# A change to a kernel

A Trainium2 kernel in raw Bass. Each change is traced through the code before it is run; then its result is given, and at the end why.

## The kernel

This version passes the check below. Parts that the changes do not touch are left out, as marked.

~~~python
from contextlib import ExitStack
import concourse.bass as bass
from concourse import mybir
F32 = mybir.dt.float32
BF16 = mybir.dt.bfloat16
I32 = mybir.dt.int32
ALU = mybir.AluOpType
ACT = mybir.ActivationFunctionType
AX = mybir.AxisListType.X
P = 128
N = 3125
D = 256
NT = -(-N // P)
NP = NT * P
TAIL_ROWS = N - (NT - 1) * P
GT = 5
NG = NT // GT
# ... lines 18 to 20 left out
NH = 32
E1 = 50000
J1 = 14
NJ1 = 392
NB1 = NJ1 // J1
FULL1 = E1 // NJ1
REST1 = E1 - FULL1 * NJ1
E2 = 32768
J2 = 16
# ... lines 30 to 36 stand in the diff
        self.eng, self.sem, self.base, self.n, self.start = eng, sem, 0, 0, 0
    def inc(self, ins):
        ins.then_inc(self.sem, 1)
        self.n += 1
    def wait(self):
        if not (isinstance(self.base, int) and self.base + self.n == 0):
            self.eng.wait_ge(self.sem, self.base + self.n)
    def seq(self, ins):
        self.inc(ins)
        self.wait()
    def at(self, i, per):
        if isinstance(i, int) and i == 0:
            self.start = self.base + self.n
        self.base, self.n, self.per = self.start + i * per, 0, per
    def end(self, trips):
        assert self.n == self.per, f"passes count {self.n}, said {self.per}"
        self.base, self.n = self.start + trips * self.per, 0
def loop(eng, trips, body):
    body(0)
    if trips > 1:
        with eng.Fori(1, trips) as i:
            body(i)
def zero(i):
    return isinstance(i, int) and i == 0
def row(tile, t):
    return tile[:, bass.ds(t, 1), :].rearrange("p a d -> p (a d)")
def table_rows(tab):
    return tab.rearrange("(t p) f -> p t f", p=P)
def kernel_body(nc, x, src, dst, edge_weight, g0_w1, g0_w2, g0_gamma, g0_beta, f0_wgat,
# ... lines 66 to 68 left out
    top = ExitStack()
    v, a = nc.vector, nc.scalar
    count = [0]
    def dram(name, shape, dt=F32):
        return nc.dram_tensor(name, shape, dt, kind="Internal").ap()
    def phase():
        ctx = ExitStack()
# ... lines 76 to 82 left out
        def sb(name, shape, dt=F32):
            return ctx.enter_context(nc.sbuf_tensor(name + tag, shape, dt))
        def ps(name, shape, dt=F32):
            return ctx.enter_context(nc.psum_tensor(name + tag, shape, dt))
        def sem(name):
            own_sems.append(nc.alloc_semaphore(name=name + tag))
            return own_sems[-1]
        return ctx, sb, ps, sem
    def keep_sb(ctx, name, shape, dt=F32):
        return ctx.enter_context(nc.sbuf_tensor(name, shape, dt))
    ticks = {}
    def hold(eng, sem, value):
        if isinstance(value, int):
            eng.wait_ge(sem, value)
        else:
            name = str(eng.engine)
            if name not in ticks:
                ticks[name] = top.enter_context(nc.semaphore("tick_" + name.split(".")[-1]))
# ... lines 101 to 106 stand in the diff
        iota_free = keep_sb(top, "iota_free", [P, P])
        iota_part = keep_sb(top, "iota_part", [P, 1])
# ... lines 109 to 131 stand in the diff
        by_dst_tab = dram("by_dst_tab", [P * NJ2, 2], I32)
        key_tab = [dram("key_tab0", [P * NJ1]), dram("key_tab1", [P * NJ2])]
# ... lines 134 to 138 left out
        def start_phase():
            ctx, sb, ps, sem = phase()
            with ctx:
                ii = sb("ii", [P, P], I32)
                ip = sb("ip", [P, 1], I32)
                iotas, made, cleared, x_in = sem("iotas"), sem("made"), sem("cleared"), sem("x_in")
                with nc.Block() as block:
                    @block.gpsimd
                    def _(pool):
                        nc.gpsimd.iota(ii[:, :], pattern=[[1, P]], base=0, channel_multiplier=0).then_inc(iotas, 1)
                        nc.gpsimd.iota(ip[:, :], pattern=[[0, 1]], base=0, channel_multiplier=1).then_inc(iotas, 1)
                    @block.sync
                    def _(sp):
                        sp.dma_start(X[:, 0:NT - 1, :], table_rows(x[0:(NT - 1) * P, :])).then_inc(x_in, 16)
                        sp.wait_ge(cleared, 1)
                        sp.dma_start(X[0:TAIL_ROWS, NT - 1, :], x[(NT - 1) * P:N, :]).then_inc(x_in, 16)
                        sp.wait_ge(x_in, 32)
# ... lines 156 to 166 left out
        def norm_phase(table=None, rows_keep=None, cols_keep=None, project=None):
# ... lines 168 to 174 left out
                stored, copied, group_free = sem("stored"), sem("copied"), sem("group_free")
                if turn:
                    turned, columns = sem("turned"), sem("columns")
# ... lines 178 to 334 left out
                psI, psT = ps("psI", [P, 512]), ps("psTot", [P, 512])
                tot, scan, t1 = sb("tot", [P, NH]), sb("scan", [P, NH]), sb("t1", [P, NH])
                summed, chain = sem("summed"), sem("chain")
                with nc.Block() as block:
                    @block.tensor
                    def _(pe):
                        nc.tensor.matmul(psI[:, 0:NH], upper[:, :], counts[:, :], start=True, stop=True)
                        nc.tensor.matmul(psT[:, 0:NH], ones[:, :], counts[:, :], start=True, stop=True).then_inc(summed, 1)
# ... lines 343 to 370 left out
                    def _(sp):
                        sp.wait_ge(cleared, 1)
                        for tile, dr in ((src1, src), (dst1, dst)):
                            sp.dma_start(tile[0:FULL1, :], dr[0:FULL1 * NJ1].rearrange("(p j) -> p j", j=NJ1)).then_inc(e_in, 16)
                            sp.dma_start(tile[FULL1:FULL1 + 1, 0:REST1], dr[FULL1 * NJ1:E1].unsqueeze(0)).then_inc(e_in, 16)
                        sp.dma_start(nexti[0:FULL1, :], dst.rearrange("(e o) -> e o", o=1)[NJ1:(FULL1 * NJ1 + 1):NJ1, :], allow_slow_non_contiguous=True).then_inc(e_in, 16)
# ... lines 377 to 489 left out
                        psH, psL = ps("psH", [P, 2, 512]), ps("psL", [P, 2, 512])
# ... lines 491 to 623 left out
        def reload_phase(table, NJ, fields, keep, pen, cont):
            ctx, sb, ps, sem = phase()
            with ctx:
                W = table.shape[1]
                rows_in = sb("rows_in", [P, NJ, W], I32)
# ... lines 629 to 631 left out
                with nc.Block() as block:
                    @block.sync
                    def _(sp):
                        grid = table.rearrange("(p j) w -> p j w", j=NJ)
                        sp.dma_start(rows_in[:, :, :], grid).then_inc(r_in, 16)
                        sp.wait_ge(cleared, 1)
                        sp.dma_start(nexti[0:P - 1, :], grid[1:P, 0, 0:1], allow_slow_non_contiguous=True).then_inc(r_in, 16)
                    @block.vector
                    def _(dve):
                        c = Count(dve, chain)
                        c.seq(v.memset(nexti[:, :], -2))
                        dve.sem_inc(cleared, 1)
# ... lines 644 to 649 left out
                        c.wait()
                        run_flags(dve, c, keyf, nextf, NJ, keep, penx, cont, tmp)
# ... lines 652 to 683 stand in the diff
                    @block.vector
                    def _(dve):
                        c = Count(dve, chain)
# ... lines 687 to 698 stand in the diff
                                for j in range(J1):
                                    hold(dve, scaled, b * J1 + j + 1)
                                    prev = carry[:, :] if j == 0 else G[:, s, j - 1, :]
# ... lines 702 to 721 stand in the diff
            with ctx:
                own = sb("own", [P, NT, D])
                HW = NP // 8
# ... lines 725 to 731 left out
                psA, psT = ps("psA", [P, 2, 512]), ps("psT", [P, 2, 512])
                ps1 = ps("ps1", [P, 2, 512])
                h_in, own_in, chain, signed = sem("h_in"), sem("own_in"), sem("chain"), sem("signed")
                hots, tailed, added, turned, columns = sem("hots"), sem("tailed"), sem("added"), sem("turned"), sem("columns")
# ... lines 736 to 751 left out
                    def _(pool):
                        for t in range(NT):
                            pool.indirect_dma_start(out=own[:, t, :], out_offset=None, in_=sum_tab,
                                                    in_offset=bass.IndirectOffsetOnAxis(ap=end0[:, t:t + 1], axis=0)).then_inc(own_in, 16)
# ... lines 756 to 857 left out
        def merge_phase(H, F, tails, cont, endrow, table, agg, self_score=None, self_rows=None, eps=None):
            W, C = 2 * H + F, F // H
# ... lines 860 to 877 left out
                    def _(sp):
                        sp.wait_ge(z_ready, 1)
                        sp.dma_start(table[table.shape[0] - 1:table.shape[0], :], zrow[:, :]).then_inc(z_stored, 16)
                    @block.gpsimd
                    def _(pool):
                        pool.wait_ge(z_stored, 16)
                        for t in range(NT):
                            pool.indirect_dma_start(out=own[:, t, :], out_offset=None, in_=table,
                                                    in_offset=bass.IndirectOffsetOnAxis(ap=endrow[:, t:t + 1], axis=0)).then_inc(own_in, 16)
# ... lines 887 to 989 left out
        def gat_phase(HG, self_score, agg):
            H, F, W = 4, 16, 24
# ... lines 992 to 1015 left out
            with ctx:
                hs, hd = sb("hs", [P, 2, J2, W]), sb("hd", [P, 2, J2, W])
                iS = sb("iS", [P, 2, 2, J2], I32)
                feat, score = sb("feat", [P, F, NJ2]), sb("score", [P, H, NJ2])
                M, AE = sb("M", [P, H, NJ2 + 1]), sb("AE", [P, 2, H, NJ2])
                ST = sb("ST", [P, NJ2, W])
                got = [sem("got0"), sem("got1")]
                staged, spread, args, exps, states, stored, chain = (sem(n) for n in ("staged", "spread", "args", "exps", "states", "stored", "chain"))
# ... lines 1024 to 1071 left out
                    def _(act):
                        act.wait_ge(args, 1)
                        flat = AE[:, :, :, :].rearrange("p n h j -> p (n h j)")
                        a.activation(flat, flat, ACT.Exp).then_inc(exps, 1)
                    @block.sync
                    def _(sp):
                        sp.wait_ge(states, 1)
                        sp.dma_start(gat_tab[0:E2, :].rearrange("(p j) w -> p j w", j=NJ2), ST[:, :, :]).then_inc(stored, 16)
                        sp.wait_ge(stored, 16)
                merge_phase(H, F, ST[:, NJ2 - 1, :], cont2, end2, gat_tab, agg, self_score[:, :, :], HG, 1e-16)
        def router_phase(agg, SC):
            F = 16
            ctx, sb, ps, sem = phase()
            with ctx:
# ... lines 1086 to 1088 left out
                with nc.Block() as block:
                    @block.sync
                    def _(sp):
                        for n, dr in enumerate((f0_bgat, f0_lng, f0_lnb)):
                            sp.dma_start(prm[:, n, :], dr.partition_broadcast(P)).then_inc(prm_in, 16)
                    @block.vector
                    def _(dve):
# ... lines 1096 to 1106 left out
                        dve.sem_inc(vars_, 1)
# ... lines 1108 to 1112 left out
                        c.seq(v.tensor_reduce(SC[:, :, :], A.rearrange("p t (h e) -> p t e h", h=4), AX, ALU.add))
                        c.seq(v.tensor_scalar(SC[:, :, :], SC[:, :, :], 0.25, None, ALU.mult))
                    @block.scalar
# ... lines 1116 to 1127 stand in the diff
                    def _(dve):
                        c = Count(dve, chain)
                        over = lambda t: t.unsqueeze(2).broadcast_to([P, NT, E])
                        numbers = iota_free[:, 0:E].unsqueeze(1).broadcast_to([P, NT, E])
                        for n in range(2):
# ... lines 1133 to 1136 left out
                            c.seq(v.tensor_tensor(mask[n][:, :, :], t1[:, :, :], over(first[:, :]), ALU.is_equal))
                            if n == 0:
# ... lines 1139 to 1144 stand in the diff
                        c.seq(v.tensor_tensor(w[:, 1, :], w[:, 0, :], e2[:, :], ALU.mult))
                        for n in range(2):
                            c.seq(v.tensor_tensor(mask[n][:, :, :], mask[n][:, :, :], over(w[:, n, :]), ALU.mult))
                        c.seq(v.tensor_tensor(G[:, :, :].rearrange("p e t -> p t e"), mask[0][:, :, :], mask[1][:, :, :], ALU.add))
                    @block.scalar
# ... lines 1150 to 1174 stand in the diff
                        nc.tensor.transpose(psA[:, 0, 0:E * FC], b1r[:, :], ident[0:E * FC, 0:E * FC]).then_inc(b1_turned, 1)
                        pe.wait_ge(chain, 1)
                        def body(g):
                            for s in range(GT):
# ... lines 1179 to 1181 left out
                                nc.tensor.transpose(psG[0:E, s % 2, 0:P], gS[:, s, :], ident[:, :]).then_inc(turned, 1)
# ... lines 1183 to 1198 left out
                    def _(dve):
                        dve.wait_ge(b1_turned, 1)
                        v.tensor_copy(b1T[:, :], psA[:, 0, 0:E * FC]).then_inc(chain, 1)
                        dve.wait_ge(chain, 1)
                        def body(g):
                            if not zero(g):
                                hold(dve, turned, g * GT)
                            v.tensor_copy(gS[:, :, :], G[:, :, bass.ds(g * GT, GT)].rearrange("p e t -> p t e")).then_inc(gs, 1)
                            for s in range(GT):
# ... lines 1208 to 1219 stand in the diff
                with nc.Block() as block:
                    @block.sync
                    def _(sp):
                        def body(i):
                            for s in range(2):
                                if not zero(i):
                                    hold(sp, rows_out, NT * (2 * i + s - 1))
                                sp.dma_start(W1s[:, s, :, :], w1[bass.ds(2 * i + s, 1), :, :].rearrange("a (k p) f -> p (a k) f", p=P)).then_inc(w_in[s], 16)
                                sp.dma_start(W2s[:, s, :, :], w2[bass.ds(2 * i + s, 1), :, :].rearrange("a (c p) d -> p (a c) d", p=P)).then_inc(w_in[s], 16)
# ... lines 1229 to 1270 left out
                    def _(act):
                        def body(i, last):
                            for n in range(IT):
# ... lines 1274 to 1276 left out
                                for f in range(FC):
                                    hold(act, hidden, (i * IT + n) * FC + f + 1)
                                    a.activation(hT[:, n % 2, f, :].rearrange("p (a c) -> p a c", a=2), psH4[f % 2][:, :, 0:HN], func,
                                                 bias=b1T[:, bass.ds((2 * i + s) * FC + f, 1)]).then_inc(acted, 1)
                        passes(act, body)
                    @block.vector
                    def _(dve):
                        def body(i, last):
                            for n in range(IT):
                                s, g = n // NG, n % NG
                                for t in range(GT):
                                    hold(dve, rows_out, (i * IT + n) * GT + t + 1)
                                    o = acc[:, g * GT + t, :]
# ... lines 1290 to 1295 stand in the diff
            SCALE = DH ** -0.5
            ctx, sb, ps, sem = phase()
            with ctx:
                Q, KV = sb("Q", [P, 2, J1, D]), sb("KV", [P, 2, J1, 2 * D])
                iS = sb("iS", [P, 2, 2, J1], I32)
                S, pen, M = sb("S", [P, 2, H, J1 + 1]), sb("pen", [P, 2, H, J1 + 1]), sb("M", [P, 2, H, J1 + 1])
                AE, L = sb("AE", [P, 2, 2, H, J1 + 1]), sb("L", [P, 2, H, J1 + 1])
                ST = sb("ST", [P, 2, J1, W])
                tmp = sb("tmp", [P, 2, D])
                got, stored = [sem("got0"), sem("got1")], [sem("stored0"), sem("stored1")]
                staged, read, args, exps, states, chain = (sem(n) for n in ("staged", "read", "args", "exps", "states", "chain"))
# ... lines 1307 to 1388 left out
        def out_phase(agg, XNR):
            H, DH = 8, 32
# ... lines 1391 to 1398 left out
                    def _(sp):
                        sp.dma_start(wo[:, :, :], g1_wout.rearrange("(k p) n -> p k n", p=P)).then_inc(w_in, 16)
                        sp.dma_start(bo[:, :], g1_bout.partition_broadcast(P)).then_inc(w_in, 16)
# ... lines 1402 to 1447 left out
        def last_norm_phase(Y):
            ctx, sb, ps, sem = phase()
            with ctx:
# ... lines 1451 to 1453 left out
                with nc.Block() as block:
                    @block.sync
                    def _(sp):
                        sp.dma_start(gam[:, :], f1_gamma.partition_broadcast(P)).then_inc(p_in, 16)
                        sp.dma_start(bet[:, :], f1_beta.partition_broadcast(P)).then_inc(p_in, 16)
# ... lines 1459 to 1479 left out
                    def _(act):
                        act.wait_ge(stats, 1)
                        a.activation(sd[:, :], mv[:, :, 1], ACT.Sqrt, bias=eps_col[:, :]).then_inc(rooted, 1)
        def finish_phase(tile):
            ctx, sb, ps, sem = phase()
            with ctx:
                out_stored = sem("out_stored")
                with nc.Block() as block:
                    @block.sync
                    def _(sp):
                        sp.dma_start(table_rows(out[0:(NT - 1) * P, :]), tile[:, 0:NT - 1, :]).then_inc(out_stored, 16)
# ... lines 1491 to 1497 stand in the diff
            gnn0_phase()
        if LAST_PHASE >= 2:
            f_ctx = ExitStack()
# ... lines 1501 to 1506 stand in the diff
                with r_ctx:
                    HG = keep_sb(r_ctx, "HG", [P, NT, 24])
                    agg0 = keep_sb(r_ctx, "agg0", [P, NT, 16])
                    self_score = keep_sb(r_ctx, "self_score", [P, NT, 4])
                    SC0 = keep_sb(r_ctx, "SC0", [P, NT, 4])
                    norm_phase(cols_keep=XNT0, project=(f0_wgat, 16, None, HG))
# ... lines 1513 to 1522 stand in the diff
                norm_phase(rows_keep=XNR, project=(g1_wqkv, 3 * D, g1_bqkv, [(q_tab, 0, D), (kv_tab, D, 2 * D)]))
                attention_phase(tails)
                agg1 = keep_sb(x_ctx, "agg1", [P, NT, D])
                merge_phase(8, D, tails[:, :], cont1, end1, att_tab, agg1)
                out_phase(agg1, XNR)
# ... lines 1528 to 1542 stand in the diff
        'L0_ffn_W_gat', 'L0_ffn_att_src', 'L0_ffn_att_dst', 'L0_ffn_b_gat', 'L0_ffn_ln_gamma', 'L0_ffn_ln_beta',
        'L0_ffn_W1', 'L0_ffn_b1', 'L0_ffn_W2', 'L0_ffn_b2', 'L0_ffn_edge_index', 'L1_gnn_W_qkv', 'L1_gnn_b_qkv',
        'L1_gnn_W_out', 'L1_gnn_b_out', 'L1_ffn_gate_w', 'L1_ffn_gate_b', 'L1_ffn_w1', 'L1_ffn_b1', 'L1_ffn_w2',
        'L1_ffn_b2', 'L1_ffn_gamma', 'L1_ffn_beta']
def kernel(**inputs):
# ... lines 1548 to 1553 left out
    for name in _INS:
        arr = _np.ascontiguousarray(inputs[name])
        arrays[f"in_{name}_dram"] = arr
        args.append(nc.dram_tensor(f"in_{name}_dram", arr.shape, _mybir.dt.from_np(arr.dtype), kind="ExternalInput").ap())
# ... lines 1558 to 1561 left out
~~~

## The check

Each version is built for the chip and then run in the instruction-level simulator with its race detector on. The run must end, and the outputs must be finite and agree with the reference within bounds. A version can fail by a data race, a semaphore race, a deadlock, NaN or inf, wrong values, a read of memory that it has not written, or a refusal by the build. The simulator fills memory that was never written with NaN and refuses most reads of bytes that still belong to an earlier tile.

## Change 1, to the kernel above

~~~diff
--- before.py
+++ after.py
@@ -30,7 +30,7 @@
 NJ2 = E2 // P
 NB2 = NJ2 // J2
 PAD_DST = NH * P - 1
-assert NB1 * J1 == NJ1 and NB1 % 2 == 0 and NB2 * J2 == NJ2 and NB2 % 2 == 0
+assert NB1 * J1 == NJ1 and NB1 % 4 == 0 and NB2 * J2 == NJ2 and NB2 % 2 == 0
 LAST_PHASE = 99
 class Count:
     def __init__(self, eng, sem):
@@ -101,6 +101,7 @@
             eng.wait_ge(sem, value)
             eng.sem_inc(ticks[name], 1)
     with top:
+        weights_in = top.enter_context(nc.semaphore("weights_in"))
         X = keep_sb(top, "X", [P, NT, D])
         ident = keep_sb(top, "ident", [P, P])
         ones = keep_sb(top, "ones", [P, P])
@@ -109,23 +110,6 @@
         upper = keep_sb(top, "upper", [P, P])
         below = keep_sb(top, "below", [P, P])
         eps_col = keep_sb(top, "eps_col", [P, 1])
-        src1 = keep_sb(top, "src1", [P, NJ1], I32)
-        dst1 = keep_sb(top, "dst1", [P, NJ1], I32)
-        keep1 = keep_sb(top, "keep1", [P, NJ1])
-        pen1 = keep_sb(top, "pen1", [P, NJ1])
-        cont1 = keep_sb(top, "cont1", [P, 1])
-        end1 = keep_sb(top, "end1", [P, NT], I32)
-        nbr0 = keep_sb(top, "nbr0", [P, NJ1], I32)
-        keep0 = keep_sb(top, "keep0", [P, NJ1])
-        cont0 = keep_sb(top, "cont0", [P, 1])
-        end0 = keep_sb(top, "end0", [P, NT], I32)
-        w0 = keep_sb(top, "w0", [P, NJ1])
-        src2 = keep_sb(top, "src2", [P, NJ2], I32)
-        dst2 = keep_sb(top, "dst2", [P, NJ2], I32)
-        keep2 = keep_sb(top, "keep2", [P, NJ2])
-        pen2 = keep_sb(top, "pen2", [P, NJ2])
-        cont2 = keep_sb(top, "cont2", [P, 1])
-        end2 = keep_sb(top, "end2", [P, NT], I32)
         xn_tab = dram("xn_tab", [NP, D])
         sum_tab = dram("sum_tab", [P * NJ1 + 1, D])
         by_src_tab = dram("by_src_tab", [P * NJ1, 3], I32)
@@ -652,32 +636,33 @@
         def gnn0_phase():
             ctx, sb, ps, sem = phase()
             with ctx:
-                G = sb("G", [P, 2, J1, D])
-                wS, kS = sb("wS", [P, 2, J1]), sb("kS", [P, 2, J1])
-                iS = sb("iS", [P, 2, J1], I32)
+                S = 4
+                G = sb("G", [P, S, J1, D])
+                wS, kS = sb("wS", [P, S, J1]), sb("kS", [P, S, J1])
+                iS = sb("iS", [P, S, J1], I32)
                 carry = sb("carry", [P, D])
                 zrow = sb("zrow", [1, D])
-                got, stored = [sem("got0"), sem("got1")], [sem("stored0"), sem("stored1")]
+                got, stored = [sem(f"got{s}") for s in range(S)], [sem(f"stored{s}") for s in range(S)]
                 staged, cols, scaled, summed = sem("staged"), sem("cols"), sem("scaled"), sem("summed")
                 chain, z_ready, z_stored = sem("chain"), sem("z_ready"), sem("z_stored")
                 with nc.Block() as block:
                     @block.gpsimd
                     def _(pool):
                         def body(i):
-                            for s in range(2):
+                            for s in range(S):
                                 if not zero(i):
                                     hold(pool, stored[s], 16 * i)
-                                nc.gpsimd.tensor_copy(iS[:, s, :], nbr0[:, bass.ds((2 * i + s) * J1, J1)]).then_inc(staged, 1)
-                                hold(pool, staged, 2 * i + s + 1)
+                                nc.gpsimd.tensor_copy(iS[:, s, :], nbr0[:, bass.ds((S * i + s) * J1, J1)]).then_inc(staged, 1)
+                                hold(pool, staged, S * i + s + 1)
                                 for j in range(J1):
                                     pool.indirect_dma_start(out=G[:, s, j, :], out_offset=None, in_=xn_tab,
                                                             in_offset=bass.IndirectOffsetOnAxis(ap=iS[:, s, j:j + 1], axis=0)).then_inc(got[s], 16)
-                        loop(pool, NB1 // 2, body)
+                        loop(pool, NB1 // S, body)
                     @block.scalar
                     def _(act):
-                        with act.Fori(0, NB1 // 2) as i:
-                            for s in range(2):
-                                hold(act, cols, 2 * i + s + 1)
+                        with act.Fori(0, NB1 // S) as i:
+                            for s in range(S):
+                                hold(act, cols, S * i + s + 1)
                                 hold(act, got[s], 16 * J1 * (i + 1))
                                 for j in range(J1):
                                     a.mul(G[:, s, j, :], G[:, s, j, :], wS[:, s, j:j + 1]).then_inc(scaled, 1)
@@ -687,12 +672,12 @@
                         v.memset(zrow[:, :], 0.0).then_inc(z_ready, 1)
                         c.seq(v.memset(carry[:, :], 0.0))
                         def body(i):
-                            c.at(i, 2 * (J1 + 1))
-                            for s in range(2):
-                                b = 2 * i + s
+                            c.at(i, S * (J1 + 1))
+                            for s in range(S):
+                                b = S * i + s
                                 sl = bass.ds(b * J1, J1)
                                 if not zero(i):
-                                    hold(dve, scaled, (b - 1) * J1)
+                                    hold(dve, scaled, (b - S + 1) * J1)
                                 v.tensor_copy(wS[:, s, :], w0[:, sl])
                                 v.tensor_copy(kS[:, s, :], keep0[:, sl]).then_inc(cols, 1)
                                 hold(dve, cols, b + 1)
@@ -702,20 +687,20 @@
                                     c.seq(v.scalar_tensor_tensor(G[:, s, j, :], prev, kS[:, s, j:j + 1], G[:, s, j, :], ALU.mult, ALU.add))
                                 c.seq(v.tensor_copy(carry[:, :], G[:, s, J1 - 1, :]))
                                 dve.sem_inc(summed, 1)
-                        loop(dve, NB1 // 2, body)
-                        c.end(NB1 // 2)
+                        loop(dve, NB1 // S, body)
+                        c.end(NB1 // S)
                     @block.sync
                     def _(sp):
                         sp.wait_ge(z_ready, 1)
                         sp.dma_start(sum_tab[P * NJ1:P * NJ1 + 1, :], zrow[:, :]).then_inc(z_stored, 16)
                         tab = sum_tab[0:P * NJ1, :].rearrange("(p j) f -> p j f", j=NJ1)
-                        with sp.Fori(0, NB1 // 2) as i:
-                            for s in range(2):
-                                sp.wait_ge(summed, 2 * i + s + 1)
-                                sp.dma_start(tab[:, bass.ds((2 * i + s) * J1, J1), :], G[:, s, :, :]).then_inc(stored[s], 16)
+                        with sp.Fori(0, NB1 // S) as i:
+                            for s in range(S):
+                                sp.wait_ge(summed, S * i + s + 1)
+                                sp.dma_start(tab[:, bass.ds((S * i + s) * J1, J1), :], G[:, s, :, :]).then_inc(stored[s], 16)
                         sp.wait_ge(z_stored, 16)
-                        for s in range(2):
-                            sp.wait_ge(stored[s], 16 * (NB1 // 2))
+                        for s in range(S):
+                            sp.wait_ge(stored[s], 16 * (NB1 // S))
                 gnn0_dense(carry)
         def gnn0_dense(tails):
             ctx, sb, ps, sem = phase()
@@ -1116,12 +1101,12 @@
                     def _(act):
                         act.wait_ge(vars_, 1)
                         a.activation(var[:, :], var[:, :], ACT.Sqrt, bias=eps_col[:, :], scale=1.0 / F).then_inc(rooted, 1)
-        def gate_phase(SC, E, G, SC_bias=None):
+        def gate_phase(SC, E, G, chosen=None, weight=None):
             ctx, sb, ps, sem = phase()
             with ctx:
                 t1, mask = sb("t1", [P, NT, E]), [sb("mask0", [P, NT, E]), sb("mask1", [P, NT, E])]
                 m, first = sb("m", [P, 2, NT]), sb("first", [P, NT])
-                e2, w = sb("e2", [P, NT]), sb("w", [P, 2, NT])
+                e2, w = sb("e2", [P, NT]), weight if weight is not None else sb("w", [P, 2, NT])
                 arg, exped, chain = sem("arg"), sem("exped"), sem("chain")
                 with nc.Block() as block:
                     @block.vector
@@ -1139,6 +1124,9 @@
                                 c.seq(v.scalar_tensor_tensor(SC[:, :, :], mask[n][:, :, :], -BIG, SC[:, :, :], ALU.mult, ALU.add))
                         c.seq(v.tensor_tensor(e2[:, :], m[:, 1, :], m[:, 0, :], ALU.subtract))
                         dve.sem_inc(arg, 1)
+                        if chosen is not None:
+                            for n in range(2):
+                                c.inc(v.tensor_copy(chosen[:, n, :, :], mask[n][:, :, :]))
                         dve.wait_ge(exped, 1)
                         c.seq(v.tensor_scalar(w[:, 0, :], e2[:, :], 1.0, None, ALU.add))
                         c.seq(v.reciprocal(w[:, 0, :], w[:, 0, :]))
@@ -1150,25 +1138,26 @@
                     def _(act):
                         act.wait_ge(arg, 1)
                         a.activation(e2[:, :], e2[:, :], ACT.Exp).then_inc(exped, 1)
-        def experts_phase(E, func, XNT, G, w1, b1, w2, b2, acc):
-            FF = w1.shape[2]
-            FC = FF // P
-            HN = GT * P // 2
-            PAIRS, IT = E // 2, 2 * NG
-            ctx, sb, ps, sem = phase()
-            with ctx:
-                b1r, b1T = sb("b1r", [E * FC, P]), sb("b1T", [P, E * FC])
+        def biases_phase(E, G, b1, b2, b1T, acc, table=None):
+            FC = b1.shape[1] // P
+            ctx, sb, ps, sem = phase()
+            with ctx:
+                b1r = sb("b1r", [E * FC, P])
                 b2s, gS, gT = sb("b2s", [E, D]), sb("gS", [P, GT, E]), sb("gT", [E, GT, P])
                 psG, psA = ps("psG", [P, 2, 512]), ps("psA", [P, 2, 512])
+                stored = sem("stored")
                 b_in, b1_turned, gs, turned, gts, biased, added, chain = (
                     sem(n) for n in ("b_in", "b1_turned", "gs", "turned", "gts", "biased", "added", "chain"))
-                W1s, W2s = sb("W1s", [P, 2, 2, FF]), sb("W2s", [P, 2, FC, D])
-                hT = sb("hT", [P, 2, FC, GT * P])
                 with nc.Block() as block:
                     @block.sync
                     def _(sp):
                         sp.dma_start(b1r[:, :], b1.rearrange("e (c p) -> (e c) p", p=P)).then_inc(b_in, 16)
                         sp.dma_start(b2s[:, :], b2).then_inc(b_in, 16)
+                        if table is not None:
+                            with sp.Fori(0, NG) as g:
+                                hold(sp, added, (g + 1) * GT)
+                                sp.dma_start(table_rows(table)[:, bass.ds(g * GT, GT), :], acc[:, bass.ds(g * GT, GT), :]).then_inc(stored, 16)
+                            sp.wait_ge(stored, 16 * NG)
                     @block.tensor
                     def _(pe):
                         pe.wait_ge(b_in, 32)
@@ -1208,12 +1197,16 @@
                                 hold(dve, biased, g * GT + s + 1)
                                 v.tensor_tensor(row(acc, g * GT + s), psA[:, s % 2, 0:D], row(acc, g * GT + s), ALU.add).then_inc(added, 1)
                         loop(dve, NG, body)
-                psH_, psY_ = None, None
-                experts_main(E, func, XNT, G, w1, w2, acc, b1T, W1s, W2s, hT, FF, FC, HN, PAIRS, IT, psG, psA)
-        def experts_main(E, func, XNT, G, w1, w2, acc, b1T, W1s, W2s, hT, FF, FC, HN, PAIRS, IT, psG, psA):
-            ctx, sb, ps, sem = phase()
-            with ctx:
-                psH4 = [psG, psA]
+        def dense_experts_phase(E, func, XNT, G, w1, w2, b1T, acc):
+            FF = w1.shape[2]
+            FC = FF // P
+            HN = GT * P // 2
+            PAIRS, IT = E // 2, 2 * NG
+            ctx, sb, ps, sem = phase()
+            with ctx:
+                W1s, W2s = sb("W1s", [P, 2, 2, FF]), sb("W2s", [P, 2, FC, D])
+                hT = sb("hT", [P, 2, FC, GT * P])
+                psH4 = [ps("psHa", [P, 2, 512]), ps("psHb", [P, 2, 512])]
                 psY = ps("psY", [P, 3, 512])
                 w_in = [sem("w_in0"), sem("w_in1")]
                 hidden, acted, rows_out, rows_read = sem("hidden"), sem("acted"), sem("rows_out"), sem("rows_read")
@@ -1290,6 +1283,222 @@
                                     gate = G[:, bass.ds(2 * i + s, 1), g * GT + t:g * GT + t + 1].rearrange("p a b -> p (a b)")
                                     v.scalar_tensor_tensor(o, psY[:, t % 3, 0:D], gate, o, ALU.mult, ALU.add).then_inc(rows_read, 1)
                         passes(dve, body)
+        E3, FF3 = f1_w1.shape[0], f1_w1.shape[2]
+        FC3 = FF3 // P
+        MAX_BLOCKS = (2 * N + E3 * (P - 1)) // P
+        SLOTS = 4
+        assert MAX_BLOCKS % SLOTS == 0
+        disp_tab = sum_tab
+        y_tab = dram("y_tab", [MAX_BLOCKS * P, D])
+        def load_experts_phase(W1r, W2r):
+            ctx, sb, ps, sem = phase()
+            with ctx:
+                with nc.Block() as block:
+                    @block.scalar
+                    def _(act):
+                        for k in range(2):
+                            act.dma_start(W1r[:, k, :, :], f1_w1[:, k * P:(k + 1) * P, :].rearrange("e p f -> p e f")).then_inc(weights_in, 16)
+                        for f in range(FC3):
+                            act.dma_start(W2r[:, f, :, :], f1_w2[:, f * P:(f + 1) * P, :].rearrange("e p d -> p e d")).then_inc(weights_in, 16)
+        def dispatch_phase(chosen, XNR, pos_out, block_expert):
+            E = E3
+            ctx, sb, ps, sem = phase()
+            with ctx:
+                both, tot, cum, S = (sb(n, [P, E, NT]) for n in ("both", "tot", "cum", "S"))
+                psI, psTot = ps("psI", [P, 512]), ps("psTot", [P, 512])
+                valid, pad_row, k128 = sb("valid", [P, 1]), sb("pad_row", [P, 1]), sb("k128", [P, NT])
+                cnt, blocks, last, off = (sb(n, [P, E]) for n in ("cnt", "blocks", "last", "off"))
+                pf, pos, pick = sb("pf", [P, 2, NT]), sb("pos", [P, 2, NT], I32), sb("pick", [P, NT, E])
+                passed, bf = sb("passed", [P, MAX_BLOCKS + 2, E]), sb("bf", [P, MAX_BLOCKS + 2])
+                chain, marked, summed, placed, moved = (sem(n) for n in ("chain", "marked", "summed", "placed", "moved"))
+                flat = lambda t: t.rearrange("p e t -> p (e t)")
+                over_t = lambda t: t.unsqueeze(2).broadcast_to([P, E, NT])
+                with nc.Block() as block:
+                    @block.tensor
+                    def _(pe):
+                        pe.wait_ge(marked, 1)
+                        nc.tensor.matmul(psI[:, 0:E * NT], upper[:, :], flat(both[:, :, :]), start=True, stop=True)
+                        nc.tensor.matmul(psTot[:, 0:E * NT], ones[:, :], flat(both[:, :, :]), start=True, stop=True).then_inc(summed, 1)
+                    @block.vector
+                    def _(dve):
+                        c = Count(dve, chain)
+                        c.seq(v.tensor_scalar(valid[:, :], iota_part[:, :], float(TAIL_ROWS), None, ALU.is_lt))
+                        for n in range(2):
+                            c.inc(v.tensor_scalar(chosen[:, n, NT - 1, :], chosen[:, n, NT - 1, :], valid[:, 0:1], None, ALU.mult))
+                        c.inc(v.tensor_scalar(pad_row[:, :], iota_part[:, :], float(MAX_BLOCKS * P + 1), None, ALU.add))
+                        c.inc(v.tensor_scalar(k128[:, :], iota_free[:, 0:NT], float(P), None, ALU.mult))
+                        c.wait()
+                        c.inc(v.tensor_scalar(valid[:, :], valid[:, :], 0.5, None, ALU.is_lt))
+                        c.seq(v.tensor_tensor(both[:, :, :].rearrange("p e t -> p t e"), chosen[:, 0, :, :], chosen[:, 1, :, :], ALU.add))
+                        dve.sem_inc(marked, 1)
+                        c.inc(v.tensor_tensor(pad_row[:, :], pad_row[:, :], valid[:, :], ALU.mult))
+                        dve.wait_ge(summed, 1)
+                        c.seq(v.tensor_copy(flat(tot[:, :, :]), psTot[:, 0:E * NT]))
+                        c.inc(v.tensor_tensor_scan(flat(cum[:, :, :]), flat(tot[:, :, :]), flat(tot[:, :, :]), 0.0, ALU.add, ALU.max))
+                        c.seq(v.tensor_reduce(cnt[:, :], tot[:, :, :], AX, ALU.add))
+                        c.seq(v.tensor_tensor(S[:, :, :], over_t(cnt[:, :]), k128[:, :].unsqueeze(1).broadcast_to([P, E, NT]), ALU.is_gt))
+                        c.seq(v.tensor_reduce(blocks[:, :], S[:, :, :], AX, ALU.add))
+                        c.seq(v.tensor_tensor_scan(last[:, :], blocks[:, :], blocks[:, :], 0.0, ALU.add, ALU.max))
+                        c.seq(v.tensor_tensor(off[:, :], last[:, :], blocks[:, :], ALU.subtract))
+                        c.seq(v.scalar_tensor_tensor(off[:, :], off[:, :], float(P), cnt[:, :], ALU.mult, ALU.add))
+                        c.seq(v.tensor_tensor(off[:, :], off[:, :], cum[:, :, NT - 1], ALU.subtract))
+                        c.inc(v.tensor_tensor(tot[:, :, :], cum[:, :, :], tot[:, :, :], ALU.subtract))
+                        c.seq(v.tensor_tensor(S[:, :, :], over_t(off[:, :]), psI[:, 0:E * NT].rearrange("p (e t) -> p e t", t=NT), ALU.add))
+                        c.seq(v.tensor_tensor(S[:, :, :], S[:, :, :], tot[:, :, :], ALU.add))
+                        for n in range(2):
+                            c.seq(v.tensor_tensor(pick[:, :, :], S[:, :, :].rearrange("p e t -> p t e"), chosen[:, n, :, :], ALU.mult))
+                            c.seq(v.tensor_reduce(pf[:, n, :], pick[:, :, :], AX, ALU.add))
+                            c.seq(v.tensor_tensor(pf[:, n, NT - 1:NT], pf[:, n, NT - 1:NT], pad_row[:, :], ALU.add))
+                        c.seq(v.tensor_scalar(pf[:, :, :], pf[:, :, :], -1.0, 0.0, ALU.add, ALU.max))
+                        c.seq(v.tensor_copy(pos[:, :, :], pf[:, :, :]))
+                        dve.sem_inc(placed, 1)
+                        c.seq(v.tensor_scalar(pf[:, :, :], pf[:, :, :], float(MAX_BLOCKS * P - 1), None, ALU.min))
+                        c.inc(v.tensor_copy(pos_out[:, :, :], pf[:, :, :]))
+                        KB = MAX_BLOCKS + 2
+                        c.seq(v.tensor_tensor(passed[:, :, :], iota_free[:, 0:KB].unsqueeze(2).broadcast_to([P, KB, E]),
+                                              last[:, :].unsqueeze(1).broadcast_to([P, KB, E]), ALU.is_ge))
+                        c.seq(v.tensor_reduce(bf[:, :], passed[:, :, :], AX, ALU.add))
+                        c.seq(v.tensor_scalar(bf[:, :], bf[:, :], float(E - 1), None, ALU.min))
+                        c.seq(v.tensor_copy(block_expert[:, :], bf[:, :]))
+                    @block.gpsimd
+                    def _(pool):
+                        pool.wait_ge(placed, 1)
+                        for t in range(NT):
+                            for n in range(2):
+                                pool.indirect_dma_start(out=disp_tab, out_offset=bass.IndirectOffsetOnAxis(ap=pos[:, n, t:t + 1], axis=0),
+                                                        in_=XNR[:, t, :], in_offset=None).then_inc(moved, 16)
+                        pool.wait_ge(moved, 16 * 2 * NT)
+        def sparse_experts_phase(block_expert, W1r, W2r, b1T):
+            KB, S = MAX_BLOCKS, SLOTS
+            PASSES = KB // S
+            ctx, sb, ps, sem = phase()
+            with ctx:
+                xb, xT, w1c = sb("xb", [P, S, D]), sb("xT", [P, 2, 2, P]), sb("w1c", [P, 2, 2, FF3])
+                hT, yb = sb("hT", [P, 2, FC3, P]), sb("yb", [P, S, D])
+                psX, psH, psY = ps("psX", [P, 2, 512]), ps("psH", [P, 2, 512]), ps("psY", [P, 2, 512])
+                x_in, y_out = [sem(f"x_in{s}") for s in range(S)], [sem(f"y_out{s}") for s in range(S)]
+                turned, columns, w1_copied, hidden, acted, rows_out, rows_read = (
+                    sem(n) for n in ("turned", "columns", "w1_copied", "hidden", "acted", "rows_out", "rows_read"))
+                disp_rows = disp_tab[0:(KB + S) * P, :].rearrange("(k p) d -> p k d", p=P)
+                y_rows = table_rows(y_tab)
+                def after(eng, sem_, value):
+                    if not isinstance(value, int) or value > 0:
+                        hold(eng, sem_, value)
+                with nc.Block() as block:
+                    @block.sync
+                    def _(sp):
+                        def load(k, s, turns):
+                            sp.dma_start(xb[:, s, :], disp_rows[:, bass.ds(k, 1), :].rearrange("p a d -> p (a d)")).then_inc(x_in[s], 16)
+                        for s in range(S):
+                            load(s, s, 0)
+                        with sp.Fori(0, PASSES) as i:
+                            for s in range(S):
+                                sp.wait_ge(turned, S * i + s + 1)
+                                load(S * i + s + S, s, i)
+                                sp.wait_ge(rows_read, S * i + s + 1)
+                                sp.dma_start(y_rows[:, bass.ds(S * i + s, 1), :].rearrange("p a d -> p (a d)"), yb[:, s, :]).then_inc(y_out[s], 16)
+                        for s in range(S):
+                            sp.wait_ge(y_out[s], 16 * PASSES)
+                            sp.wait_ge(x_in[s], 16 * (PASSES + 1))
+                    @block.tensor
+                    def _(pe):
+                        def turn(k, s, i):
+                            hold(pe, x_in[s], 16 * (i + 1))
+                            after(pe, columns, k - 1)
+                            nc.tensor.transpose(psX[:, s % 2, 0:P], xb[:, s, 0:P], ident[:, :])
+                            nc.tensor.transpose(psX[:, s % 2, P:D], xb[:, s, P:D], ident[:, :]).then_inc(turned, 1)
+                        def up(k, s):
+                            hold(pe, columns, k + 1)
+                            hold(pe, w1_copied, k + 1)
+                            after(pe, acted, k - 1)
+                            for f in range(FC3):
+                                for c in range(2):
+                                    ins = nc.tensor.matmul(psH[:, s % 2, f * P:(f + 1) * P], w1c[:, s % 2, c, f * P:(f + 1) * P],
+                                                           xT[:, s % 2, c, :], start=(c == 0), stop=(c == 1))
+                            ins.then_inc(hidden, 1)
+                        def down(k, s):
+                            e = pe.value_load(block_expert[0:1, bass.ds(k, 1)], min_val=0, max_val=E3 - 1)
+                            hold(pe, acted, k + 1)
+                            after(pe, rows_read, k - 1)
+                            for f in range(FC3):
+                                ins = nc.tensor.matmul(psY[:, s % 2, 0:D], hT[:, s % 2, f, :], W2r[:, f, bass.ds(e, 1), :].rearrange("p a d -> p (a d)"),
+                                                       start=(f == 0), stop=(f == FC3 - 1))
+                            ins.then_inc(rows_out, 1)
+                        turn(0, 0, 0)
+                        turn(1, 1, 0)
+                        pe.wait_ge(weights_in, 16 * (2 + FC3))
+                        up(0, 0)
+                        def body(i):
+                            for s in range(S):
+                                k = S * i + s
+                                up(k + 1, (s + 1) % S)
+                                turn(k + 2, (s + 2) % S, i if s + 2 < S else i + 1)
+                                down(k, s)
+                        loop(pe, PASSES, body)
+                    @block.scalar
+                    def _(act):
+                        def relu(k, s):
+                            e = act.value_load(block_expert[0:1, bass.ds(k, 1)], min_val=0, max_val=E3 - 1)
+                            hold(act, hidden, k + 1)
+                            after(act, rows_out, k - 1)
+                            for f in range(FC3):
+                                ins = a.activation(hT[:, s % 2, f, :], psH[:, s % 2, f * P:(f + 1) * P], ACT.Relu, bias=b1T[:, bass.ds(e * FC3 + f, 1)])
+                            ins.then_inc(acted, 1)
+                        relu(0, 0)
+                        def body(i):
+                            for s in range(S):
+                                relu(S * i + s + 1, (s + 1) % S)
+                        loop(act, PASSES, body)
+                    @block.vector
+                    def _(dve):
+                        def first_weights(k, s):
+                            e = dve.value_load(block_expert[0:1, bass.ds(k, 1)], min_val=0, max_val=E3 - 1)
+                            after(dve, hidden, k - 1)
+                            v.tensor_copy(w1c[:, s % 2, :, :], W1r[:, :, bass.ds(e, 1), :].rearrange("p c a f -> p c (a f)")).then_inc(w1_copied, 1)
+                        def spread(k, s):
+                            hold(dve, turned, k + 1)
+                            after(dve, hidden, k - 1)
+                            v.tensor_copy(xT[:, s % 2, :, :].rearrange("p c t -> p (c t)"), psX[:, s % 2, 0:D]).then_inc(columns, 1)
+                        dve.wait_ge(weights_in, 16 * (2 + FC3))
+                        for k in range(2):
+                            spread(k, k)
+                            first_weights(k, k)
+                        def body(i):
+                            for s in range(S):
+                                k = S * i + s
+                                first_weights(k + 2, (s + 2) % S)
+                                spread(k + 2, (s + 2) % S)
+                                hold(dve, rows_out, k + 1)
+                                if not zero(i):
+                                    hold(dve, y_out[s], 16 * i)
+                                v.tensor_copy(yb[:, s, :], psY[:, s % 2, 0:D]).then_inc(rows_read, 1)
+                        loop(dve, PASSES, body)
+        def combine_phase(pos, weight, ACC):
+            ctx, sb, ps, sem = phase()
+            with ctx:
+                Y = sb("Y", [P, 2, NT, D])
+                rows_in, chain = sem("rows_in"), sem("chain")
+                got = [sem(f"got{g}") for g in range(NG)]
+                with nc.Block() as block:
+                    @block.sync
+                    def _(sp):
+                        sp.dma_start(ACC[:, :, :], table_rows(xn_tab)).then_inc(rows_in, 16)
+                    @block.gpsimd
+                    def _(pool):
+                        for t in range(NT):
+                            for n in range(2):
+                                pool.indirect_dma_start(out=Y[:, n, t, :], out_offset=None, in_=y_tab,
+                                                        in_offset=bass.IndirectOffsetOnAxis(ap=pos[:, n, t:t + 1], axis=0)).then_inc(got[t // GT], 16)
+                    @block.vector
+                    def _(dve):
+                        c = Count(dve, chain)
+                        dve.wait_ge(rows_in, 16)
+                        for g in range(NG):
+                            dve.wait_ge(got[g], 16 * 2 * GT)
+                            for n in range(2):
+                                for t in range(g * GT, (g + 1) * GT):
+                                    c.inc(v.scalar_tensor_tensor(ACC[:, t, :], Y[:, n, t, :], weight[:, n, t:t + 1], ACC[:, t, :], ALU.mult, ALU.add))
+                                c.wait()
         def attention_phase(tails):
             H, DH = 8, 32
             W = 2 * H + D
@@ -1491,7 +1700,13 @@
                         sp.dma_start(out[(NT - 1) * P:N, :], tile[0:TAIL_ROWS, NT - 1, :]).then_inc(out_stored, 16)
                         sp.wait_ge(out_stored, 32)
         start_phase()
-        if LAST_PHASE >= 1:
+        g_ctx = ExitStack()
+        with g_ctx:
+            nbr0 = keep_sb(g_ctx, "nbr0", [P, NJ1], I32)
+            keep0 = keep_sb(g_ctx, "keep0", [P, NJ1])
+            cont0 = keep_sb(g_ctx, "cont0", [P, 1])
+            end0 = keep_sb(g_ctx, "end0", [P, NT], I32)
+            w0 = keep_sb(g_ctx, "w0", [P, NJ1])
             sort_phase(E1, NJ1, J1, src, [dst, edge_weight], key_tab[0], by_src_tab, end0, P * NJ1)
             reload_phase(by_src_tab, NJ1, [(1, nbr0), (2, w0)], keep0, None, cont0)
             norm_phase(table=xn_tab)
@@ -1501,6 +1716,12 @@
             with f_ctx:
                 G0 = keep_sb(f_ctx, "G0", [P, 4, NT])
                 XNT0 = keep_sb(f_ctx, "XNT0", [P, NG, 2, GT * P])
+                src2 = keep_sb(f_ctx, "src2", [P, NJ2], I32)
+                dst2 = keep_sb(f_ctx, "dst2", [P, NJ2], I32)
+                keep2 = keep_sb(f_ctx, "keep2", [P, NJ2])
+                pen2 = keep_sb(f_ctx, "pen2", [P, NJ2])
+                cont2 = keep_sb(f_ctx, "cont2", [P, 1])
+                end2 = keep_sb(f_ctx, "end2", [P, NT], I32)
                 r_ctx = ExitStack()
                 sort_phase(E2, NJ2, J2, f0_edges[1, :], [f0_edges[0, :]], key_tab[1], by_dst_tab, end2, E2)
                 reload_phase(by_dst_tab, NJ2, [(0, dst2), (1, src2)], keep2, pen2, cont2)
@@ -1513,10 +1734,18 @@
                     gat_phase(HG, self_score, agg0)
                     router_phase(agg0, SC0)
                     gate_phase(SC0, 4, G0)
-                experts_phase(4, ACT.Gelu, XNT0, G0, f0_w1, f0_b1, f0_w2, f0_b2, X)
+                b1T0 = keep_sb(f_ctx, "b1T0", [P, 16])
+                biases_phase(4, G0, f0_b1, f0_b2, b1T0, X)
+                dense_experts_phase(4, ACT.Gelu, XNT0, G0, f0_w1, f0_w2, b1T0, X)
         if LAST_PHASE >= 3:
             x_ctx = ExitStack()
             with x_ctx:
+                src1 = keep_sb(x_ctx, "src1", [P, NJ1], I32)
+                dst1 = keep_sb(x_ctx, "dst1", [P, NJ1], I32)
+                keep1 = keep_sb(x_ctx, "keep1", [P, NJ1])
+                pen1 = keep_sb(x_ctx, "pen1", [P, NJ1])
+                cont1 = keep_sb(x_ctx, "cont1", [P, 1])
+                end1 = keep_sb(x_ctx, "end1", [P, NT], I32)
                 graph_phase()
                 XNR = keep_sb(x_ctx, "XNR", [P, NT, D])
                 tails = keep_sb(x_ctx, "att_tails", [P, 16 + D])
@@ -1528,15 +1757,28 @@
         if LAST_PHASE >= 4:
             e_ctx = ExitStack()
             with e_ctx:
+                G1 = keep_sb(e_ctx, "G1", [P, E3, NT])
+                weight1 = keep_sb(e_ctx, "weight1", [P, 2, NT])
+                pos1 = keep_sb(e_ctx, "pos1", [P, 2, NT], I32)
+                block_expert = keep_sb(e_ctx, "block_expert", [P, MAX_BLOCKS + 2], I32)
+                b1T1 = keep_sb(e_ctx, "b1T1", [P, E3 * FC3])
+                w_ctx = ExitStack()
+                with w_ctx:
+                    W1r = keep_sb(w_ctx, "W1r", [P, 2, E3, FF3])
+                    W2r = keep_sb(w_ctx, "W2r", [P, FC3, E3, D])
+                    load_experts_phase(W1r, W2r)
+                    r_ctx = ExitStack()
+                    with r_ctx:
+                        XNR = keep_sb(r_ctx, "XNR1", [P, NT, D])
+                        SC1 = keep_sb(r_ctx, "SC1", [P, NT, E3])
+                        chosen = keep_sb(r_ctx, "chosen", [P, 2, NT, E3])
+                        norm_phase(rows_keep=XNR, project=(f1_gw, E3, f1_gb, SC1))
+                        gate_phase(SC1, E3, G1, chosen, weight1)
+                        dispatch_phase(chosen, XNR, pos1, block_expert)
+                        biases_phase(E3, G1, f1_b1, f1_b2, b1T1, XNR, table=xn_tab)
+                    sparse_experts_phase(block_expert, W1r, W2r, b1T1)
                 ACC = keep_sb(e_ctx, "ACC", [P, NT, D])
-                G1 = keep_sb(e_ctx, "G1", [P, 16, NT])
-                XNT1 = keep_sb(e_ctx, "XNT1", [P, NG, 2, GT * P])
-                r_ctx = ExitStack()
-                with r_ctx:
-                    SC1 = keep_sb(r_ctx, "SC1", [P, NT, 16])
-                    norm_phase(rows_keep=ACC, cols_keep=XNT1, project=(f1_gw, 16, f1_gb, SC1))
-                    gate_phase(SC1, 16, G1)
-                experts_phase(16, ACT.Relu, XNT1, G1, f1_w1, f1_b1, f1_w2, f1_b2, ACC)
+                combine_phase(pos1, weight1, ACC)
                 last_norm_phase(ACC)
         finish_phase(X)
 _INS = ['x', 'src', 'dst', 'edge_weight', 'L0_gnn_weight1', 'L0_gnn_weight2', 'L0_gnn_gamma', 'L0_gnn_beta',
~~~

### Trace

1. Hunks in order.
- Assert on NB1: `% 4`.
- New top semaphore `weights_in`.
- The sort tensors for sets 0, 1 and 2 move from `top` to `g_ctx`, `x_ctx` and `f_ctx`.
- `gnn0_phase`: two slots become `S = 4` for G, wS, kS, iS, `got`, `stored`.
- `gate_phase`: `chosen` and `weight` outputs.
- `experts_phase` splits into `biases_phase` (psG, psA, optional table store) and `dense_experts_phase` (psHa, psHb, psY).
- New load, dispatch, sparse and combine phases, with `disp_tab = sum_tab` and a new `y_tab`.
- Driver: `b1T0`, then a phase 4 with `W1r`, `W2r`, `XNR1`, and `ACC` afterwards.

2. Constants. NJ1 = ceil(50000/128) = 391 would disagree with 392, but 392 = 28·14 is the padded value. NB1 = 28 and 28 % 4 = 0, giving 7 passes. MAX_BLOCKS with E3 = 16 (the old calls used 16) is (6250 + 2032)//128 = 64. That bounds the sum of ceilings, and 64 % 4 = 0.

3. gnn0. Can wS slot s be rewritten before ScalarE has finished block b−4? `hold(dve, scaled, (b - S + 1) * J1)`: at b = 4 it waits for 14, at b = 27 for 336, which is blocks 0..23 complete. That is exact.
`c.at(i, S * (J1 + 1))` is 60, and the body counts 4·15 = 60. Pool waits `stored[s]` at 16·i before it reuses G and iS. The store follows `summed`, which follows `scaled` and `got`, so the old gathers are over. The last waits are 16·7 per slot. Closed.

4. Moved tensors. `nbr0`, `w0`, `keep0`, `cont0`, `end0` are allocated before `sort_phase`/`reload_phase` fill them, and `gnn0_phase` runs inside `g_ctx`. Set 2 is allocated before its sort, set 1 before `graph_phase`. Closures look the names up at the call. Whether a left-out line of `start_phase` touches one is not printed.

5. `gate_phase`. Both masks were finished by `c.seq`. The copies into `chosen` use `c.inc`, and the next `c.seq` waits for them before the later in-place `mask[n]` multiply. Weights go to `weight1`, kept in `e_ctx`. Closed.

6. `biases_phase`. Is `xn_tab` stored before the rows are final? `hold(sp, added, (g + 1) * GT)` asks for 5, 10, ..., 25, one increment per finished row. The end waits for 16·5. It runs after dispatch waited `moved` at 16·50, so changing XNR in place cannot alter a scatter. `b1T1` has the copied width E·FC; `b1T0` is 16 wide, which fits FC = 4 for four experts. The dense phase needs 2 + 2 + 3 = 7 PSUM banks, biases 4, sparse 6.

7. Dispatch arithmetic. `both` is ready at `marked`. Both matmuls precede `summed`, and the Trainium skill's TensorE page states that matmuls complete in program order. E·NT = 400 columns fit a bank. Each VectorE operation has at most one PSUM input.
The scan add-then-max with nonnegative inputs is a running sum. `blocks` counts t with cnt > 128t, and 25 steps cover 3125. `off` becomes 128·start − (count before the expert); exclusive `cum` plus psI plus off, minus 1, is the slot if `upper` includes the diagonal. Its construction is left out; the `-1.0` and the `+ 1` in pad_row agree with inclusive.
In-place steps wait: the `tot` rewrite is counted, and the following `c.seq` covers it before `tot` is read.

8. Padding. For p ≥ 53 in tile 24, pf = 8193 + p − 1 = 8192 + p, below 68·128 = 8704 and inside sum_tab's 50177 rows. `pos_out` is clipped to 8191. Do two writes meet? For t = 24, n = 0 and n = 1 both scatter `XNR[:, 24, :]` to rows 8245..8319 with no wait between. The skill's DMA page does not order two DMAs, even on one queue. Both carry identical bytes and `moved` is waited in full before any reader, so values are safe. A detector resolving row addresses could still report a write-write overlap; how the checker treats indirect destinations is not shown. This remains a risk.

9. Unwritten reads. Gaps inside expert blocks hold old `sum_tab` rows. gnn0 stored all P·NJ1 rows, so they are written and still allocated. `disp_rows` reaches block 67 by the prefetch `S * i + s + S` at i = 15, s = 3. `block_expert` has 66 columns; `first_weights` reaches 65. y_tab gets all 64 blocks.

10. Sparse loop by hand. At k = 0, PE runs up(1), turn(2), down(0). up(1) needs `columns` 2 and `w1_copied` 2, made in the DVE prologue. turn(2) needs x_in[2] = 16 and columns 1. down(0) needs acted 1 from relu(0).
DVE body 0 needs hidden 1, turned 3, rows_out 1, all produced in that order. At k = 2, turn(4) needs x_in[0] = 32: SP loads block 4 after turned 1. In general turn(k+2) needs the load at SP step k−2, which follows rows_read k−2, already reachable after down(k−3).
At k = 63, up(64) needs columns 65 from DVE body 62; turn(65) then feeds spread(65). relu(64) needs hidden 65. x_in ends at 16·17. No cycle.

11. Slot reuse. psX: `columns` k−1 for turn(k). xT and w1c: `hidden` k−1. psH: `acted` k−1. hT: `rows_out` k−1. psY: `rows_read` k−1. yb: `y_out[s]` at 16·i. Each names exactly the reader of k−2, or the slot's last store. xb reloads after `turned` k+1. Same-bank accumulation groups in psH run one after another, so clearing bits costs nothing.

12. Weights. W1r and W2r are in flight across phases. PE and VectorE both wait `16 * (2 + FC3)`, the full total of a semaphore not drawn from `own_sems`, before first use. ScalarE needs only b1T1.

13. Space and builder. FF3 is not printed; psH allows at most 512, where W1r + W2r are 131072 bytes. With X and XNR1 (51200) and small tiles about 190 KiB is held, and dispatch adds about 13 KiB. That is below about 208 KiB, though norm's locals are left out. `value_load` on PE, ScalarE and VectorE, and the semaphore-free load phase, rest on unseen builder behaviour.

14. Combine. `got[g]` waits for 160, its ten gathers; ACC is loaded under rows_in; n = 0 and n = 1 are parted by `c.wait()`. ACC reuses W1r's space after the sparse phase has ended.

15. Weighing. No printed line yields wrong values or a cycle. The riskiest access is the double pad-row scatter, closed for values by equal bytes and `pool.wait_ge(moved, 16 * 2 * NT)`, not for strict ordering. Space during the norm comes next. The forecast is a pass, with a data race as the main alternative.

Verdict before the run: it passes the check (chance of passing: 63 in 100).

### Result

The version failed with a data race.

~~~text
RaceCondition: Single-core race (core 0)
WRITE(sum_tab) without proper synchronization with prior op WRITE(sum_tab) that updates moved_35 to 784, but this WRITE only waited on moved_35 >= 0 since its last clear or decrement (480 increments before that are not counted). Both are SDMA packets (numbered per (queue, engine) ring, over the whole run, in the order their producers registered them): prior is packet #2459 on SWDGE queue 0 (qPoolDynamic) engine 5; current is packet #2460 on SWDGE queue 0 (qPoolDynamic) engine 5: same ring (engine 5), but no packet from #2459 up to (not including) #2460 carries DMB or WB, and a bit on the later [cut]
Prior Instruction I-11260 :  PL DMACopy out=[dt.float32@sum_tab_set:[[256, 50177], [1, 256]]] in=[dt.float32@XNR1_set+6144:[[6400, 128], [1, 256]], dt.int32@pos_35_set+24:[[50, 128], [1, 1]], R[Pool_last_index_11258]] queue=qPoolDynamic mode=Copy oob_is_err=True cce_op=AluOpType.bypass single_packet=False ant_dge_precooked=False  update:S[moved_35]+=16
Current Instruction I-11263 :  PL DMACopy out=[dt.float32@sum_tab_set:[[256, 50177], [1, 256]]] in=[dt.float32@XNR1_set+6144:[[6400, 128], [1, 256]], dt.int32@pos_35_set+49:[[50, 128], [1, 1]], R[Pool_last_index_11261]] queue=qPoolDynamic mode=Copy oob_is_err=True cce_op=AluOpType.bypass single_packet=False ant_dge_precooked=False  update:S[moved_35]+=16
~~~

## Trying a fix

Step 8 found this fault. `I-11260` reads `pos_35_set+24`, `I-11263` reads `pos_35_set+49`: the two tile-24 scatters into `sum_tab`. `moved_35` reaches 784 = 16·49 with the first; the second waited for 0. It needs a wait for 784; the message is cut afterwards.

~~~diff
--- before.py
+++ after.py
@@ -1366,4 +1366,6 @@
                         for t in range(NT):
                             for n in range(2):
+                                if t == NT - 1 and n == 1:
+                                    pool.wait_ge(moved, 16 * (2 * NT - 1))
                                 pool.indirect_dma_start(out=disp_tab, out_offset=bass.IndirectOffsetOnAxis(ap=pos[:, n, t:t + 1], axis=0),
                                                         in_=XNR[:, t, :], in_offset=None).then_inc(moved, 16)
~~~

The wait counts all 49 earlier scatters in full, so the first write of the padding rows has landed before the fiftieth is issued. Its own increment follows the wait, and the last wait for 800 stays reachable. Real rows have distinct slots. No space or address changes. What remains is a fault that the run had not reached in the biases, sparse or combine phase; their counts close by hand, so a pass is likely. Chance of passing: 84 in 100.

The patched version passed the check.

The run confirms that ordering the last scatter cures the fault; it was not run on a chip. The shared count makes that scatter wait for all 49 earlier ones, although only one of them overlaps it, so its overlap in time with the others is given up. A `pad_row` value for n = 1 that is higher by 128 would give the two scatters separate padding rows and need no wait. "Real rows have distinct slots" rests on `upper`, whose construction is left out.

## Why change 1 failed

The deciding rule comes from the check: writes of the same bytes of memory by two DMAs need an order even when the data agree. The DMA page of the Trainium skill states that DMAs on one engine and queue are not ordered; the full completion count is what orders them. Before the change there was no `dispatch_phase`: the experts ran over all rows, so no padding row was scattered to a slot.

On a chip the values should survive (not run): both writes carry the same bytes, `moved` is waited in full before any reader, and `y_tab` stores only blocks 0..63, while these rows lie in block 64.

The trace in hindsight. Step 8 found the fault but did not decide it. It computed the right pair and rows and cited the page that denies any order, then held that "values are safe" and left the overlap as "a risk". Step 15 repeated that: "closed for values by equal bytes". Equal bytes protect values, not ordering, and the check names a data race as a failure by itself.

Step 8 also left open how the checker treats indirect destinations. The printed code already held an unordered overlap, certain on every schedule: `pad_row` has no `n`, and the failing loop has no wait between its two `indirect_dma_start` calls. Step 15 named the riskiest access, but its forecast of a pass was wrong: it should have forecast the data race.

The recounted numbers hold: 64 blocks, 50 scatters, last prefetch block 67, 131072 bytes of weights at FF3 = 512. The patched version keeps the space use and the `value_load` calls that step 13 left unsettled, and passed with them.

To carry over. When a scatter sends padding rows to dummy slots, compute the dummy rows for every DMA in flight; two unordered DMAs that write the same row fail the race check even if the bytes are identical and no result uses them.
